# A change to a kernel

A Trainium2 kernel in raw Bass. Each change is traced through the code before it is run; then its result is given, and at the end why.

## The inputs

The reference program's inputs, by name, type and shape:

~~~text
x: float32 [8, 128, 512]
itok_B_2_6: int32 [8]
itok_Bx16_0_63: int32 [8, 16]
itok_B_207_1644: int32 [8]
condB_codebook: float32 [8]
itok_B_3_7: int32 [8]
L0_cond_W_gate: float32 [1376, 512]
L0_cond_W_up: float32 [1376, 512]
L0_cond_W_down: float32 [512, 1376]
L0_cond_A_gate: float32 [1, 16, 16, 512]
L0_cond_B_gate: float32 [1, 16, 1376, 16]
L0_cond_A_up: float32 [1, 16, 16, 512]
L0_cond_B_up: float32 [1, 16, 1376, 16]
L0_cond_A_down: float32 [1, 16, 16, 1376]
L0_cond_B_down: float32 [1, 16, 512, 16]
L1_cond_Wq: float32 [4096, 512]
L1_cond_Wk: float32 [1024, 512]
L1_cond_Wv: float32 [1024, 512]
L1_cond_Wo: float32 [512, 4096]
L1_cond_q_norm_w: float32 [128]
L1_cond_k_norm_w: float32 [128]
L1_cond_k_cache: float32 [64, 32, 8, 128]
L1_cond_v_cache: float32 [64, 32, 8, 128]
L2_cond_weight: float32 [512, 512]
L2_cond_scale_log: float32 [512, 4, 1]
L2_cond_lora_A: float32 [64, 512]
L2_cond_lora_B: float32 [512, 64]
L3_cond_weight: float32 [8, 512, 512]
~~~

## The kernel

This version passes the check below. Parts that the changes do not touch are left out, as marked.

~~~python
from contextlib import ExitStack
import numpy as np
import concourse.bass as bass
from concourse import mybir
F32 = mybir.dt.float32
F32R = mybir.dt.float32r
BF16 = mybir.dt.bfloat16
I32 = mybir.dt.int32
ALU = mybir.AluOpType
ACT = mybir.ActivationFunctionType
AX_X = mybir.AxisListType.X
P = 128
B, T, HID = 8, 128, 512
C = HID // P
F = 1376
FC = 11
FTAIL = F - (FC - 1) * P
RANK = 16
HALF = 4
HT = HALF * T
FP = FC * P
CH = FC + 1
D, HQ, HK = 128, 32, 8
REP = HQ // HK
NPP, PSIZE = 16, 32
L = NPP * PSIZE
LC = L // P
# ... lines 28 to 30 left out
QW = REP * D
QKV = QW + 2 * D
# ... lines 33 to 37 left out
SCALE = 1.0 / float(np.sqrt(D))
# ... lines 39 to 47 left out
class Unit:
    def __init__(self, turn, k):
        self.turn, self.k = turn, k
    def __add__(self, n):
        return Unit(self.turn, self.k + n)
    def exists(self):
        return self.turn is not None or 0 <= self.k < UNITS
    def back(self, n):
        return self.turn is not None or self.k >= n
    def new_head(self):
        return self.k % B == 0 and self.exists() and (self.turn is not None or self.k > 0)
    @property
    def seq(self):
        return self.k % B
    @property
    def head(self):
        return self.k // B if self.turn is None else self.turn + self.k // B
    def count(self, per, n):
        return self.k * per + n if self.turn is None else self.turn * (B * per) + (self.k * per + n)
    def heads(self, per, n):
        return (self.k // B) * per + n if self.turn is None else self.turn * per + ((self.k // B) * per + n)
def run_steps(engine, step):
    for k in range(DEPTH):
        step(Unit(None, k))
    with engine.Fori(0, HK - 1) as turn:
        for k in range(DEPTH, DEPTH + B):
            step(Unit(turn, k))
    for k in range(UNITS - B + DEPTH, UNITS + DEPTH - 1):
        step(Unit(None, k))
def staged(u, kind, c):
    n = c // 2 + 1 + (2 if kind == "out" else 0)
    return u.heads(4 * 16, 16 * n)
# ... lines 80 to 83 left out
def cond_resid_kernel(nc, ins, out):
    ctx = ExitStack()
    with ctx:
# ... lines 87 to 92 left out
        k_pages = dram("k_pages", (B, L, HK, D))
        v_pages = dram("v_pages", (B, L, HK, D))
        w2_dram = dram("w2_dram", (P, C, HID))
        sc0 = ctx.enter_context(nc.psum_tensor("sc0", [P, 2, 512], F32))
        sc1 = ctx.enter_context(nc.psum_tensor("sc1", [P, 2, 512], F32))
        ring0 = ctx.enter_context(nc.psum_tensor("ring0", [P, 512], F32))
        ring1 = ctx.enter_context(nc.psum_tensor("ring1", [P, 512], F32))
        o_ps = ctx.enter_context(nc.psum_tensor("o_ps", [P, 512], F32))
        proj_ps = ctx.enter_context(nc.psum_tensor("proj_ps", [P, 512], F32))
        score_ps = [sc0, sc1]
        ring = [ring0, ring1]
        gate_ps = [sc0[:, 0, :], sc0[:, 1, :]]
        up_ps = [sc1[:, 0, :], sc1[:, 1, :]]
        seq_ps = [o_ps[:, :], proj_ps[:, :], sc0[:, 0, :], sc1[:, 0, :]]
        down_ps = [o_ps[:, :], proj_ps[:, :]]
        x_sb = keep("x_sb", [P, B, HID])
        rope_tab = keep("rope_tab", [P, 4, B, D])
        mask = keep("mask", [P, B, KEYS], BF16)
        ident = keep("ident", [P, P])
        half_neg = keep("half_neg", [P, 8])
        idx = keep("idx", [1, B * NPP + 2 * B], I32)
# ... lines 114 to 127 stand in the diff
        blk = l0_sb("blk", [P, 2 * HT], BF16)
        tb_h = l0_sb("tb_h", [P, 3, HT], F32R)
        tb_l = l0_sb("tb_l", [P, 3, HT], F32R)
        e_sb = l0_sb("e_sb", [P, 2, HT])
        wd_raw = l0_sb("wd_raw", [P, 3, HID])
        lbd = l0_sb("lbd", [P, HID])
        wd_h = l0_sb("wd_h", [P, 2, HID], F32R)
        wd_l = l0_sb("wd_l", [P, 2, HID], F32R)
        prep = l0_sb("prep", [P, 9, HID])
        l2a = l0_sb("l2a", [LORA2, HID])
        l2b = l0_sb("l2b", [LORA2, HID])
        small = l0_sb("small", [P, 40])
        len_i = l0_sb("len_i", [P, B], I32)
        pos_i = l0_sb("pos_i", [P, B], I32)
        nw = l0_sb("nw", [P, 3, D])
        key_i = e_sb[:, 1, :].bitcast(I32)
        tb_raw = e_sb[:, 0, :]
        xT_raw = x_sb[:, HALF:, :]
        l0.close()
# ... lines 147 to 165 stand in the diff
        sq_k = l1_sb("sq_k", [P, D])
        q_cos = l1_sb("q_cos", [P, QW])
        q_sin = l1_sb("q_sin", [P, QW])
        k_cos = l1_sb("k_cos", [P, D])
        k_sin = l1_sb("k_sin", [P, D])
        qTh = l1_sb("qTh", [P, 2, QW], F32R)
        qTl = l1_sb("qTl", [P, 2, QW], F32R)
        kTh = l1_sb("kTh", [P, 2, KEYS], F32R)
        kTl = l1_sb("kTl", [P, 2, KEYS], F32R)
        p_sb = l1_sb("p_sb", [P, 6, KEYS])
        pTh = l1_sb("pTh", [P, KC, QW], F32R)
        pTl = l1_sb("pTl", [P, KC, QW], F32R)
        oTh = l1_sb("oTh", [P, QW], F32R)
        oTl = l1_sb("oTl", [P, QW], F32R)
        var = l1_sb("var", [P, 2, 8])
        rstd = l1_sb("rstd", [P, 2, 8])
        top = l1_sb("top", [P, 8])
        bias = l1_sb("bias", [P, 8])
        total = l1_sb("total", [P, 8])
        inv = l1_sb("inv", [P, 8])
# ... lines 186 to 189 left out
        w2 = l2_sb("w2", [P, C, HID])
        w3 = l2_sb("w3", [P, 2, C, HID])
# ... lines 192 to 195 left out
        ident_set iota_set blk_set const_set w2_put w2_in w2_ready delta delta_copied scale_exp w2_loaded
        t_done gate_up exp_g ln_g sigmoid gated lad_used down x1_added
        step_done ang_ready sin_ready rope_ready mask_ready x1T x1h x1l wqkv_h wqkv_l wo_h wo_l
        q_done kv_done q_copied k_copied q_sq k_sq q_ss k_ss q_var k_var q_pow k_pow
# ... lines 200 to 203 left out
        S = {n: sem(n) for n in names}
# ... lines 205 to 209 left out
        stage_in = [sem(f"stage_in_{n}") for n in range(2)]
# ... lines 211 to 214 left out
        def w_count(q):
            whole, n = divmod(q, CH)
            if q % 2 == 0:
                return (whole * (B + CH // 2 - 1) + B + n // 2) * 16
            return (whole * (CH // 2) + n // 2 + 1) * 16
        def wd_block(q):
            whole, n = divmod(q, CH)
            return whole * FC + n
        def wd_source(q):
            return lbd[:, :] if q % CH == FC else wd_raw[:, wd_block(q) % 3, :]
# ... lines 225 to 229 left out
        def _(sp):
            def load(dst, src, s):
                sp.dma_start(dst, src).then_inc(s, 16)
            load(idx[:, 0:B * NPP], ins["pages"].rearrange("(a b) n -> a (b n)", a=1), S["idx_in"])
            load(idx[:, B * NPP:B * NPP + B], ins["ad0"].rearrange("(a b) -> a b", a=1), S["idx_in"])
            load(idx[:, B * NPP + B:], ins["ad3"].rearrange("(a b) -> a b", a=1), S["idx_in"])
            load(xT_raw, ins["xT"][:, :, 0:HT], S["xT_in"])
            sp.wait_ge(S["idx_in"], 48)
            def adapter(b):
                return sp.value_load(idx[0:1, B * NPP + b:B * NPP + b + 1], min_val=0, max_val=15)
            def load_w(q):
                hf, n = divmod(q, CH)
                if q >= 2:
                    sp.wait_ge(S["w_lo"], q - 1)
# ... lines 244 to 249 left out
                if m == FC - 1:
                    sp.wait_ge(S["w_zero"], hf + 1)
# ... lines 252 to 255 left out
            def load_wd(q):
                hf, n = divmod(q, CH)
                r = wd_block(q)
                if r >= 3:
                    before = r - 3
                    sp.wait_ge(S["wd_lo"], before // FC * CH + before % FC + 1)
                if n == FC - 1:
                    sp.wait_ge(S["wd_zero"], hf + 1)
                load(wd_raw[0:rows(n), r % 3, :], ins["WdT"][n * P:n * P + rows(n), :], wd_in[r % 3])
            copied = [0]
            def copy_keys(many):
                for n in range(copied[0], min(copied[0] + many, B * NPP)):
                    b, j = divmod(n, NPP)
                    pg = sp.value_load(idx[0:1, n:n + 1], min_val=0, max_val=63)
                    load(k_pages[b, j * PSIZE:(j + 1) * PSIZE, :, :].rearrange("s h d -> s (h d)"),
                         ins["k_cache"][bass.ds(pg, 1), :, :, :].rearrange("a s h d -> (a s) (h d)"), k_page_in[b])
                copied[0] += many
# ... lines 273 to 276 left out
            sp.wait_ge(S["xl_set"], C)
            load(xT_raw, ins["xT"][:, :, HT:], S["xT_in"])
            load(x_sb[:, 0:HALF, :], ins["x"][0:HALF].rearrange("b t n -> t b n"), x_in[0])
            for b in range(B):
                load(lbd[b * RANK:(b + 1) * RANK, :],
                     ins["BdT"][bass.ds(adapter(b), 1), :, :].rearrange("a r f -> (a r) f"), S["lbd_in"])
            for q in range(4, CH):
                load_w(q)
                copy_keys(5)
            for n in range(3):
                load_wd(n)
            load_w(CH)
            load_w(CH + 1)
            for n in range(3, FC):
                load_wd(n)
                copy_keys(1)
            sp.wait_ge(S["xl_set"], 2 * C)
            load(x_sb[:, HALF:, :], ins["x"][HALF:].rearrange("b t n -> t b n"), x_in[1])
# ... lines 295 to 304 stand in the diff
            def load_k(u):
                if u.turn is None and u.k < B or u.turn is not None:
                    sp.wait_ge(k_page_in[u.seq], NPP * 16)
                if u.turn is not None or u.k >= 1:
                    sp.wait_ge(S["kcT"], u.count(1, 0))
                sp.dma_start(k_raw[:, :, :], of_head(k_pages, u)).then_inc(k_load, 16)
            def load_v(u):
                if u.turn is None and u.k < B or u.turn is not None:
                    sp.wait_ge(v_page_in[u.seq], NPP * 16)
                if u.turn is not None or u.k >= 1:
                    sp.wait_ge(S["vl_set"], u.count(1, 0))
                sp.dma_start(v_raw[:, :, :], of_head(v_pages, u)).then_inc(v_load, 16)
            def load_wqkv(u, c):
                sp.dma_start(stage[:, c % 2, :],
                             ins["Wqkv"][bass.ds(u.head, 1), :, c, :].rearrange("a p n -> (a p) n")
                             ).then_inc(stage_in[c % 2], 16)
            def load_wo(u, h):
                sp.dma_start(stage[:, h % 2, 0:HID],
# ... lines 323 to 340 stand in the diff
                        sp.wait_ge(S["wqkv_l"], u.heads(C, h + 3))
                    else:
                        sp.wait_ge(S["wo_l"], u.heads(REP, h - 1))
                    load_wo(u, h)
            def load_in(u, c):
                if u.new_head():
                    if c < 2:
                        sp.wait_ge(S["wo_l"], (u + -1).heads(REP, c + 3))
                    else:
                        sp.wait_ge(S["wqkv_l"], u.heads(C, c - 1))
                    load_wqkv(u, c)
            def step(u):
                load_out(u + -3, 3)
                load_out(u + -1, 0)
                if u.exists() and (u.turn is not None or u.k > 0):
                    load_k(u)
                load_in(u + 4, 0)
                load_out(u + -1, 1)
                if (u + -1).exists() and (u.turn is not None or u.k > 1):
                    load_v(u + -1)
# ... lines 361 to 364 left out
            run_steps(sp, step)
            sp.wait_ge(S["kv_done"], UNITS)
            load(w2[:, :, :], w2_dram, S["w2_loaded"])
            for b in range(B):
                if b >= 2:
                    sp.wait_ge(S["l3_done"], b - 1)
                a = sp.value_load(idx[0:1, B * NPP + B + b:B * NPP + B + b + 1], min_val=0, max_val=7)
                load(w3[:, b % 2, :, :], ins["W3T"][bass.ds(a, 1), :, :, :].rearrange("a p c n -> (a p) c n"), w3_load[b % 2])
            for b in range(B):
                sp.wait_ge(S["x4_added"], b + 1)
                load(out[b, :, :], x_sb[:, b, :], S["stored"])
            sp.wait_ge(S["stored"], 16 * B)
        @block.gpsimd
        def _(pool):
            pool.dma_start(len_i[:, :], ins["lens"].partition_broadcast(P)).then_inc(S["len_in"], 16)
            pool.dma_start(nw[:, 2, 0:D // 2], ins["inv_freq"].partition_broadcast(P)).then_inc(S["nw_in"], 16)
# ... lines 381 to 403 left out
            for b in range(B):
                n = B * NPP + b
# ... lines 406 to 412 left out
            def copy_values(first, last):
                for n in range(first, last):
                    b, j = divmod(n, NPP)
# ... lines 416 to 422 left out
            for g in range(C):
                if g:
                    pool.wait_ge(S["w2_put"], 16 * g)
                pool.dma_start(prep[:, 0, :], ins["W2T"][:, g, :]).then_inc(S["w2_in"], 16)
                pool.dma_start(prep[:, 1, :], ins["slT"][g, :].partition_broadcast(P)).then_inc(S["w2_in"], 16)
                copy_values(g * 2 * NPP, (g + 1) * 2 * NPP)
                pool.wait_ge(S["w2_ready"], g + 1)
                pool.dma_start(w2_dram[:, g, :], prep[:, 0, :]).then_inc(S["w2_put"], 16)
            def split_v(u):
# ... lines 432 to 434 left out
                pool.tensor_tensor(vl[:, u.k % 2, :, :], v_raw[:, :, :], vh[:, u.k % 2, :, :].bitcast(F32), ALU.subtract
                                   ).then_inc(S["vl_set"], 1)
            def turn_and_norm(u):
# ... lines 438 to 452 left out
                if u.back(1):
# ... lines 454 to 458 left out
                if u.back(2):
# ... lines 460 to 463 left out
                if u.back(2):
# ... lines 465 to 474 left out
        def _(act_e):
# ... lines 476 to 479 left out
            def group_scale(g):
# ... lines 481 to 483 left out
                act_e.activation(prep[:, 2, :], ring[1][:, :], ACT.Copy).then_inc(S["delta_copied"], 1)
                act_e.wait_ge(S["w2_in"], 32 * (g + 1))
                act_e.activation(prep[:, 1, :], prep[:, 1, :], ACT.Exp).then_inc(S["scale_exp"], 1)
            def split_x(hf):
                act_e.wait_ge(S["xT_in"], 16 * (hf + 1))
                if hf:
                    act_e.wait_ge(S["gate_up"], 2 * FC)
                for c in range(C):
                    act_e.activation(xT_h[:, c, :], xT_raw[:, c, :], ACT.Copy).then_inc(S["xh_set"], 1)
            def split_w(q):
                hf, n = divmod(q, CH)
                act_e.wait_ge(w_in[q % 2], w_count(q))
                if n == 0:
                    if hf:
                        act_e.wait_ge(S["gate_up"], 2 * (hf * FC - 1))
                    for k in range(2):
                        i = act_e.activation(w_h[:, q % 2, k, 0:C, :].rearrange("p c (b r) -> p b c r", b=B),
                                             lora_factors(q % 2)[:, k, :, :, :], ACT.Copy)
# ... lines 502 to 504 left out
                if m == 0:
                    if hf:
                        act_e.wait_ge(S["gate_up"], 2 * hf * FC)
                elif m == 1:
                    act_e.wait_ge(S["t_done"], 2 * hf + 2)
                else:
                    act_e.wait_ge(S["gate_up"], 2 * (hf * FC + m - 1))
                if q == 1:
                    act_e.wait_ge(S["lb_in"], B * 16)
                act_e.activation(w_h[:, q % 2, :, 0:C, :], w_blocks(q % 2), ACT.Copy)
                act_e.activation(w_h[:, q % 2, :, C, :], lb[:, :, m * P:(m + 1) * P], ACT.Copy).then_inc(S["w_hi"], 1)
            def high_t(hf, k):
                act_e.wait_ge(S["t_masked"], 3 * hf + k + 1)
                act_e.activation(tb_h[:, k, :], tb_raw, ACT.Copy).then_inc(S["t_hi"], 1)
            def high_act(n):
                act_e.wait_ge(S["act_f"], n + 1)
                if n == FC:
                    act_e.wait_ge(S["down"], HALF)
                act_e.activation(act_h[:, n % FC, :], e_sb[:, n % 2, :], ACT.Copy).then_inc(S["act_hi"], 1)
                if n == 0:
                    act_e.wait_ge(S["lad_in"], 2 * B * 16)
                if n >= 2:
                    act_e.wait_ge(S["lad_used"], n - 1)
                act_e.activation(lad_h[:, n % 2, :].rearrange("p (b r) -> p b r", b=B), lad[:, :, n % FC, :], ACT.Copy
                                 ).then_inc(S["lad_hi"], 1)
            def split_wd(q):
                if q % CH == FC:
                    act_e.wait_ge(S["lbd_in"], 16 * B)
                else:
                    act_e.wait_ge(wd_in[wd_block(q) % 3], 16 * (wd_block(q) // 3 + 1))
# ... lines 535 to 540 stand in the diff
                n = B * NPP + b
                a = act_e.value_load(idx[0:1, n:n + 1], min_val=0, max_val=15)
                act_e.dma_start(lb[b * RANK:(b + 1) * RANK, :, 0:F],
                                ins["BguT"][bass.ds(a, 1), :, :, :].rearrange("a r k f -> (a r) k f")).then_inc(S["lb_in"], 16)
                if b == 3:
                    split_x(0)
            split_w(0)
            split_w(1)
            high_t(0, 0)
            high_t(0, 1)
            sines()
            for hf in range(2):
                for m in range(FC):
                    n = hf * FC + m
                    if m < FC - 1:
                        split_w(hf * CH + m + 2)
                    act_e.wait_ge(S["gate_up"], 2 * n + 1)
                    if n >= 2:
# ... lines 559 to 561 left out
                    if n == 1:
                        act_e.wait_ge(S["key_copied"], 1)
                    e = e_sb[:, n % 2, :]
                    act_e.activation(e, gate_ps[n % 2], ACT.Exp, scale=-1.0).then_inc(S["exp_g"], 1)
                    if m:
                        high_act(n - 1)
                    act_e.wait_ge(S["exp_g"], n + 1)
                    act_e.activation(e, e, ACT.Ln, bias=1.0).then_inc(S["ln_g"], 1)
                    act_e.wait_ge(S["ln_g"], n + 1)
                    act_e.activation(e, e, ACT.Exp, scale=-1.0).then_inc(S["sigmoid"], 1)
                    if m == 3:
                        group_scale(2 * hf)
                high_act(hf * FC + FC - 1)
                split_wd(hf * CH)
                split_wd(hf * CH + 1)
                high_t(hf, 2)
                for k in range(2, CH):
# ... lines 579 to 584 stand in the diff
                    if hf == 0 and k == 7:
                        split_w(CH + 1)
                        high_t(1, 0)
                        high_t(1, 1)
            for b in range(B):
# ... lines 590 to 605 stand in the diff
            def new_wo(u, h):
                if u.new_head():
                    split_wo(u, h)
            def exp(u, h):
                if not u.exists():
                    return
                act_e.wait_ge(S["biased"], u.count(REP, h + 1))
                if h == 0 and u.back(1):
                    act_e.wait_ge(S["inverted"], u.count(REP, 0))
                act_e.activation(p_sb[:, p_slot(u, h), :], p_sb[:, p_slot(u, h), :], ACT.Exp, bias=bias[:, h:h + 1],
                                 scale=rstd[:, u.k % 2, h:h + 1], accum_out=total[:, h:h + 1]
                                 ).then_inc(S["exped"], 1)
            def normalise(u, h):
                if not u.exists():
                    return
                act_e.wait_ge(S["inverted"], u.count(REP, h + 1))
                act_e.activation(p_sb[:, p_slot(u, h), :], p_sb[:, p_slot(u, h), :], ACT.Copy,
                                 scale=inv[:, h:h + 1]).then_inc(S["normed_s"], 1)
            def high_pt(u, c):
# ... lines 625 to 627 left out
                if u.back(1):
                    act_e.wait_ge(S["pv"], u.count(KC, c + 1 - KC))
                act_e.activation(pTh[:, c, :], ring[c % 2][:, :], ACT.Copy).then_inc(S["pth"], 1)
            def high_v(u):
# ... lines 632 to 634 left out
                if u.back(2):
                    act_e.wait_ge(S["pv"], (u + -2).count(KC, KC))
                act_e.activation(vh[:, u.k % 2, :, :], v_raw[:, :, :], ACT.Copy).then_inc(S["vh_set"], 1)
            def high_o(u):
# ... lines 639 to 641 left out
                if u.back(1):
                    act_e.wait_ge(S["y"], u.count(1, 0))
                act_e.activation(oTh[:, :], o_ps[:, :], ACT.Copy).then_inc(S["oh"], 1)
            def copy_q(u):
# ... lines 646 to 648 left out
                if u.back(1):
                    act_e.wait_ge(S["qcos"], u.count(1, 0))
                    act_e.wait_ge(S["qsin"], u.count(2, 0))
                act_e.activation(q_sb[:, :], proj_ps[:, :], ACT.Copy).then_inc(S["q_copied"], 1)
            def square_q(u):
# ... lines 654 to 656 left out
                if u.back(1):
                    act_e.wait_ge(S["q_ss"], u.count(1, 0))
                act_e.activation(sq_q[:, :], q_sb[:, :], ACT.Square).then_inc(S["q_sq"], 1)
            def copy_k(u):
                if not u.exists():
                    return
                act_e.wait_ge(S["kv_done"], u.count(1, 1))
                if u.back(1):
                    act_e.wait_ge(S["kcos"], u.count(1, 0))
                    act_e.wait_ge(S["ksin"], u.count(2, 0))
                act_e.activation(k_sb[:, :], proj_ps[:, 0:D], ACT.Copy).then_inc(S["k_copied"], 1)
            def high_new_v(u):
                if not u.exists():
                    return
                act_e.wait_ge(S["kv_done"], u.count(1, 1))
                if u.back(4):
                    act_e.wait_ge(S["pv"], (u + -4).count(KC, KC))
                act_e.activation(vnh[:, u.k % 4, :], proj_ps[:, D:2 * D], ACT.Copy).then_inc(S["vnh_set"], 1)
            def square_k(u):
# ... lines 676 to 678 left out
                if u.back(1):
                    act_e.wait_ge(S["k_ss"], u.count(1, 0))
                act_e.activation(sq_k[:, :], k_sb[:, :], ACT.Square).then_inc(S["k_sq"], 1)
            def slot_free(u):
                if u.back(2):
                    act_e.wait_ge(S["score"], (u + -2).count(REP, REP))
            def high_cached_k(u):
                if not u.exists():
                    return
                slot_free(u)
                act_e.wait_ge(S["kcT"], u.count(1, 1))
                act_e.activation(kTh[:, u.k % 2, 0:L], ring[1][:, :], ACT.Copy).then_inc(S["kch"], 1)
            def high_q(u):
                if not u.exists():
                    return
                slot_free(u)
                act_e.wait_ge(S["qT"], u.count(1, 1))
                act_e.activation(qTh[:, u.k % 2, :], ring[0][:, :], ACT.Copy).then_inc(S["qh"], 1)
            def high_new_k(u):
                if not u.exists():
                    return
# ... lines 700 to 709 stand in the diff
                exp(u + -2, 1)
                high_q(u + -1)
                new_wqkv(u, 2)
                high_new_k(u + -1)
                exp(u + -2, 2)
                new_wqkv(u, 3)
                new_wo(u + -2, 0)
                exp(u + -2, 3)
                normalise(u + -2, 1)
                normalise(u + -2, 2)
                new_wo(u + -2, 1)
                copy_q(u)
                high_pt(u + -2, 0)
                high_pt(u + -2, 1)
                exp(u + -1, 0)
                copy_k(u)
                high_pt(u + -2, 2)
                high_new_v(u)
                new_wqkv(u + 1, 0)
                square_k(u)
                high_pt(u + -2, 3)
                new_wo(u + -2, 2)
                high_pt(u + -2, 4)
                square_q(u)
# ... lines 734 to 739 stand in the diff
                if b >= 2:
                    act_e.wait_ge(S["l2_done"], b - 1)
                act_e.activation(x2T[:, b % 2, :, :], ring[0][:, :].rearrange("p (c t) -> p c t", c=C),
                                 ACT.Copy).then_inc(S["x2T_copied"], 1)
                act_e.wait_ge(S["x3T_done"], b + 1)
                if b >= 2:
                    act_e.wait_ge(S["l3_done"], b - 1)
                act_e.activation(x3T[:, b % 2, :, :], ring[1][:, :].rearrange("p (c t) -> p c t", c=C),
                                 ACT.Copy).then_inc(S["x3T_copied"], 1)
        @block.tensor
        def _(pe):
            mm = nc.tensor.matmul
            pe.wait_ge(S["ident_set"], 2)
            def delta(g):
                if g:
                    pe.wait_ge(S["delta_copied"], g)
                else:
# ... lines 757 to 765 left out
            def lora_in(hf):
                q = hf * CH
# ... lines 768 to 778 left out
            def gate_up(n):
                hf, m = divmod(n, FC)
                q = hf * CH + m + 1
                pe.wait_ge(S["w_hi"], q + 1)
                pe.wait_ge(S["w_lo"], q + 1)
                for k, bank in enumerate((gate_ps, up_ps)):
# ... lines 785 to 792 left out
                    three(bank[n % 2], [((w_h[:, q % 2, k, C, :], w_l[:, q % 2, k, C, :]), (tb_h[:, k, :], tb_l[:, k, :]))],
                          False, True).then_inc(S["gate_up"], 1)
            def lora_down(n):
# ... lines 796 to 800 left out
                i = three(ring[0][:, :], [((lad_h[:, n % 2, :], lad_l[:, n % 2, :]), (act_h[:, m, :], act_l[:, m, :]))],
                          m == 0, m == FC - 1)
                i.then_inc(S["lad_used"], 1)
            def down(hf, k):
                q = hf * CH + k
# ... lines 806 to 813 left out
                for j in range(HALF):
                    ts = slice(j * T, (j + 1) * T)
                    a = (act_h[:, k, ts], act_l[:, k, ts]) if k < FC else (tb_h[:, 2, ts], tb_l[:, 2, ts])
                    i = three(seq_ps[j], [(a, (wd_h[:, q % 2, :], wd_l[:, q % 2, :]))], k == 0, k == FC)
                    if k == FC:
                        i.then_inc(S["down"], 1)
# ... lines 820 to 822 left out
            for hf in range(2):
                for m in range(FC):
                    n = hf * FC + m
                    gate_up(n)
# ... lines 827 to 833 left out
                for k in range(CH):
                    down(hf, k)
# ... lines 836 to 844 left out
            def project(u, cols, width, name):
# ... lines 846 to 850 left out
                for c in range(C):
                    if cols == 0 and b == 0:
                        pe.wait_ge(S["wqkv_h"], u.heads(C, c + 1))
                        pe.wait_ge(S["wqkv_l"], u.heads(C, c + 1))
                    for a, w in ((xh, wh), (xh, wl), (xl, wh)):
# ... lines 856 to 858 left out
            def project_q(u):
                if not u.exists():
                    return
                if u.back(3):
# ... lines 863 to 869 left out
            def project_kv(u):
# ... lines 871 to 873 left out
                project(u, QW, 2 * D, "kv_done")
            def scores(u, h):
                if not u.exists():
                    return
                hs = slice(h * D, (h + 1) * D)
# ... lines 879 to 882 left out
                if h >= 2 or u.back(1):
# ... lines 884 to 905 left out
            def attend(u, c):
# ... lines 907 to 909 left out
                if c == 0:
                    pe.wait_ge(S["vl_set"], u.count(1, 1))
                    pe.wait_ge(S["vnl_set"], u.count(1, 1))
                    if u.back(1):
                        pe.wait_ge(S["ol"], u.count(1, 0))
                if c < LC:
# ... lines 916 to 921 left out
            def output(u):
# ... lines 923 to 932 left out
                for h in range(REP):
                    if u.seq == 0:
                        pe.wait_ge(S["wo_h"], u.heads(REP, h + 1))
                        pe.wait_ge(S["wo_l"], u.heads(REP, h + 1))
                    hs = slice(h * D, (h + 1) * D)
                    for a, w in ((oTh, woh), (oTh, wol), (oTl, woh)):
# ... lines 939 to 941 left out
            def transpose_keys(u):
# ... lines 943 to 945 left out
                if u.back(2):
# ... lines 947 to 951 left out
                for c in range(LC):
                    i = nc.tensor.transpose(ring[1][:, c * P:(c + 1) * P], k_raw[:, c, :], ident[:, :])
                i.then_inc(S["kcT"], 1)
            def transpose_queries(u):
# ... lines 956 to 958 left out
                if u.back(2):
# ... lines 960 to 1025 left out
        def _(dve):
# ... lines 1027 to 1044 left out
            def reduce_angles(n):
# ... lines 1046 to 1049 left out
                then(v.tensor_scalar(turns, turns, ROUND, None, ALU.subtract))
# ... lines 1051 to 1055 left out
            def split_x(hf):
                for c in range(C):
                    dve.wait_ge(S["xh_set"], C * hf + c + 1)
                    v.tensor_tensor(xT_l[:, c, :], xT_raw[:, c, :], xT_h[:, c, :].bitcast(F32), ALU.subtract
                                    ).then_inc(S["xl_set"], 1)
            def split_w(q):
                hf, n = divmod(q, CH)
                dve.wait_ge(S["w_hi"], q + 1)
                if n == 0:
                    for k in range(2):
                        i = v.tensor_tensor(w_l[:, q % 2, k, 0:C, :].rearrange("p c (b r) -> p b c r", b=B),
                                            lora_factors(q % 2)[:, k, :, :, :],
                                            w_h[:, q % 2, k, 0:C, :].rearrange("p c (b r) -> p b c r", b=B).bitcast(F32),
                                            ALU.subtract)
# ... lines 1070 to 1072 left out
                v.tensor_tensor(w_l[:, q % 2, :, C, :], lb[:, :, m * P:(m + 1) * P], w_h[:, q % 2, :, C, :].bitcast(F32),
                                ALU.subtract)
                v.tensor_tensor(w_l[:, q % 2, :, 0:C, :], w_blocks(q % 2), w_h[:, q % 2, :, 0:C, :].bitcast(F32),
                                ALU.subtract).then_inc(S["w_lo"], 1)
# ... lines 1077 to 1079 left out
            def mask_t(hf, k):
# ... lines 1081 to 1087 left out
                v.tensor_tensor(tb_raw, ring[k % 2][:, :], blk[:, hf * HT:(hf + 1) * HT], ALU.mult
                                ).then_inc(S["t_masked"], 1)
                dve.wait_ge(S["t_hi"], 3 * hf + k + 1)
                v.tensor_tensor(tb_l[:, k, :], tb_raw, tb_h[:, k, :].bitcast(F32), ALU.subtract).then_inc(S["t_lo"], 1)
            def split_wd(q):
                dve.wait_ge(S["wd_hi"], q + 1)
                v.tensor_tensor(wd_l[:, q % 2, :], wd_source(q), wd_h[:, q % 2, :].bitcast(F32), ALU.subtract
                                ).then_inc(S["wd_lo"], 1)
                if q % CH == FC - 4:
# ... lines 1097 to 1136 left out
            def weight2(g, part):
# ... lines 1138 to 1150 left out
                        v.tensor_scalar(leaf[n], norm, t, code[:, 2 * n + 1:2 * n + 2], ALU.is_gt, ALU.mult)
                        then(v.tensor_scalar(tmp, norm, t, code[:, 2 * n:2 * n + 1], ALU.is_le, ALU.mult))
                        then(v.tensor_tensor(leaf[n], leaf[n], tmp, ALU.add))
                elif part == 3:
                    for t, low, high in ((1, 0, 1), (5, 2, 3), (3, 0, 2)):
                        then(v.tensor_scalar(tmp, norm, thr[:, t:t + 1], None, ALU.is_gt))
                        then(v.copy_predicated(leaf[low], tmp.bitcast(I32), leaf[high]))
                elif part == 4:
                    then(v.tensor_tensor(tmp, leaf[0], norm, ALU.subtract))
                    then(v.tensor_tensor(tmp, tmp, norm, ALU.add))
                    then(v.tensor_tensor(tmp, tmp, scale, ALU.mult))
                    v.tensor_tensor(w, tmp, delta, ALU.add).then_inc(S["w2_ready"], 1)
            def low_act(n):
                dve.wait_ge(S["act_hi"], n + 1)
                v.tensor_tensor(act_l[:, n % FC, :], e_sb[:, n % 2, :], act_h[:, n % FC, :].bitcast(F32), ALU.subtract
                                ).then_inc(S["act_lo"], 1)
                dve.wait_ge(S["lad_hi"], n + 1)
# ... lines 1168 to 1173 stand in the diff
                    if m < FC - 1:
                        split_w(hf * CH + m + 2)
                    if m:
                        low_act(n - 1)
                    e = e_sb[:, n % 2, :]
                    dve.wait_ge(S["sigmoid"], n + 1)
                    v.tensor_tensor(e, gate_ps[n % 2], e, ALU.mult).then_inc(S["gated"], 1)
                    dve.wait_ge(S["gated"], n + 1)
                    dve.wait_ge(S["gate_up"], 2 * n + 2)
                    v.tensor_tensor(e, up_ps[n % 2], e, ALU.mult).then_inc(S["act_f"], 1)
                    if n == 0:
                        masks()
                    elif n == 1:
                        rotary_tables()
                    elif n == 2:
                        codebook()
                    if 4 <= m < 9:
                        weight2(2 * hf, m - 4)
                low_act(hf * FC + FC - 1)
                split_wd(hf * CH)
                split_wd(hf * CH + 1)
# ... lines 1195 to 1200 stand in the diff
                        split_w(CH)
                        split_x(1)
                    if hf == 0 and k == 7:
                        split_w(CH + 1)
                        mask_t(1, 0)
                        mask_t(1, 1)
                dve.wait_ge(x_in[hf], 16)
                for j in range(HALF):
                    b = hf * HALF + j
                    dve.wait_ge(S["down"], b + 1)
                    v.tensor_tensor(x_sb[:, b, :], x_sb[:, b, :], seq_ps[j], ALU.add).then_inc(S["x1_added"], 1)
            for b in range(B):
# ... lines 1213 to 1226 stand in the diff
            def new_wo(u, h):
                if u.new_head():
                    split_wo(u, h)
            def mask_max(u, h):
                if not u.exists():
                    return
                dve.wait_ge(S["score"], u.count(REP, h + 1))
                ago = 2 if h < 2 else 1
                if u.back(ago):
                    dve.wait_ge(S["pt"], (u + -ago).count(KC, KC))
                dve.sem_inc(S["max_begun"], 1)
                v.tensor_tensor_reduce(out=p_sb[:, p_slot(u, h), :].rearrange("p (s k) -> p s k", s=2),
                                       in0=score_ps[h % 2][:, :, 0:SPLIT],
                                       in1=mask[:, u.seq, :].rearrange("p (s k) -> p s k", s=2),
                                       scale=1.0, scalar=LOWEST, op0=ALU.add, op1=ALU.max,
                                       accum_out=top[:, h:h + 1]).then_inc(S["topped"], 1)
                dve.wait_ge(S["topped"], u.count(REP, h + 1))
                if h == 0:
                    dve.wait_ge(S["q_pow"], u.count(1, 1))
                if u.back(1):
# ... lines 1247 to 1249 left out
            def invert(u, h):
# ... lines 1251 to 1253 left out
                if (h == 1 or h == 2) and u.back(1):
# ... lines 1255 to 1262 left out
            def low_pt(u, c):
# ... lines 1264 to 1266 left out
                v.tensor_tensor(pTl[:, c, :], ring[c % 2][:, :], pTh[:, c, :].bitcast(F32), ALU.subtract
                                ).then_inc(S["ptl"], 1)
            def low_o(u):
# ... lines 1270 to 1272 left out
                v.tensor_tensor(oTl[:, :], o_ps[:, :], oTh[:, :].bitcast(F32), ALU.subtract).then_inc(S["ol"], 1)
# ... lines 1274 to 1278 left out
            def cos_q(u):
# ... lines 1280 to 1282 left out
                if u.back(1):
                    dve.wait_ge(S["qT"], u.count(1, 0))
                v.tensor_tensor(q_cos[:, :].rearrange("p (h d) -> p h d", h=REP),
                                q_sb[:, :].rearrange("p (h d) -> p h d", h=REP),
                                rope_tab[:, 0, u.seq, :].unsqueeze(1).to_broadcast([P, REP, D]),
                                ALU.mult).then_inc(S["qcos"], 1)
            def mean_square_q(u):
# ... lines 1290 to 1293 left out
                if u.back(2):
# ... lines 1295 to 1298 left out
                v.tensor_scalar(var[:, par, 0:REP], var[:, par, 0:REP], 1.0 / D, EPS, ALU.mult, ALU.add
                                ).then_inc(S["q_var"], 1)
            def low_cached_k(u):
# ... lines 1302 to 1304 left out
                v.tensor_tensor(kTl[:, u.k % 2, 0:L], ring[1][:, :], kTh[:, u.k % 2, 0:L].bitcast(F32), ALU.subtract
                                ).then_inc(S["kcl"], 1)
            def cos_k(u):
# ... lines 1308 to 1310 left out
                if u.back(1):
                    dve.wait_ge(S["knT"], u.count(1, 0))
                v.tensor_tensor(k_cos[:, :], k_sb[:, :], rope_tab[:, 2, u.seq, :], ALU.mult).then_inc(S["kcos"], 1)
            def mean_square_k(u):
# ... lines 1315 to 1318 left out
                if u.back(2):
# ... lines 1320 to 1322 left out
                v.tensor_scalar(var[:, par, REP:REP + 1], var[:, par, REP:REP + 1], 1.0 / D, EPS, ALU.mult, ALU.add
                                ).then_inc(S["k_var"], 1)
            def low_new_v(u):
# ... lines 1326 to 1328 left out
                v.tensor_tensor(vnl[:, u.k % 4, :], proj_ps[:, D:2 * D], vnh[:, u.k % 4, :].bitcast(F32), ALU.subtract
# ... lines 1330 to 1335 left out
                v.tensor_tensor(k_cos[:, :], k_cos[:, :], k_sin[:, :], ALU.add).then_inc(S["ksum"], 1)
            def scale_k(u):
                if not u.exists():
                    return
                dve.wait_ge(S["ksum"], u.count(1, 1))
                dve.wait_ge(S["k_pow"], u.count(1, 1))
                v.tensor_scalar(k_cos[:, :], k_cos[:, :], rstd[:, u.k % 2, REP:REP + 1], None, ALU.mult
                                ).then_inc(S["krope"], 1)
            def low_q(u):
                if not u.exists():
                    return
                dve.wait_ge(S["qh"], u.count(1, 1))
                v.tensor_tensor(qTl[:, u.k % 2, :], ring[0][:, :], qTh[:, u.k % 2, :].bitcast(F32), ALU.subtract
                                ).then_inc(S["ql"], 1)
            def low_new_k(u):
                if not u.exists():
                    return
# ... lines 1353 to 1362 stand in the diff
                normalise(u + -2, 0)
                invert(u + -2, 3)
                new_wo(u + -2, 0)
                normalise(u + -2, 3)
                mask_max(u + -1, 0)
                new_wo(u + -2, 1)
                mask_max(u + -1, 1)
                low_pt(u + -2, 0)
                low_pt(u + -2, 1)
                cos_q(u)
                cos_k(u)
                low_pt(u + -2, 2)
                invert(u + -1, 0)
                low_new_v(u)
                new_wqkv(u + 1, 0)
                low_pt(u + -2, 3)
                mean_square_k(u)
# ... lines 1380 to 1409 left out
def kernel(**inputs):
# ... lines 1411 to 1423 left out
    wq = g["L1_cond_Wq"].T.reshape(HID, HK, QW)
    wk = g["L1_cond_Wk"].T.reshape(HID, HK, D)
    wv = g["L1_cond_Wv"].T.reshape(HID, HK, D)
    arrays = {
        "x": g["x"],
        "xT": blocks(g["x"].reshape(B * T, HID).T),
# ... lines 1430 to 1434 left out
        "inv_freq": _np.float32(1.0) / _np.power(10000.0, _np.arange(0, D, 2) / D).astype(_np.float32),
# ... lines 1436 to 1444 left out
        "WoT": g["L1_cond_Wo"].T.reshape(HK, REP, D, HID).transpose(0, 2, 1, 3),
# ... lines 1446 to 1459 left out
    out = nc.dram_tensor("out", (B, T, HID), F32, kind="ExternalOutput").ap()
# ... lines 1461 to 1463 left out
~~~

## The check

Each version is built for the chip and then run in the instruction-level simulator with its race detector on. The run must end, and the outputs must be finite and agree with the reference within bounds. A version can fail by a data race, a semaphore race, a deadlock, NaN or inf, wrong values, a read of memory that it has not written, or a refusal by the build. The simulator fills memory that was never written with NaN and refuses most reads of bytes that still belong to an earlier tile. The race detector takes semaphore waits and drains, with what follows from them, as order. Queue order serves between TensorE's matmuls and transposes, except in the row-tile case below; on another engine it does not order a compute instruction's write after an earlier compute instruction's read, whatever the distance. It also counts as data races, when nothing orders them, two engines on one PSUM bank and 32-partition quadrant, reads included; two matmuls from different row tiles of one tiling mode into one bank and quadrant; and two Pool instructions in which different Q7 cores both read or both write the same 16 partitions, the cores being counted from each operand's start partition. A wait on an engine's compute instruction covers its earlier compute instructions. Most reads of SBUF or PSUM bytes last written under another tensor's name are refused, padding included.

## Change 1, to the kernel above

~~~diff
--- before.py
+++ after.py
@@ -114,14 +114,14 @@
         l0 = ExitStack()
         def l0_sb(name, shape, dt=F32):
             return l0.enter_context(nc.sbuf_tensor(name, shape, dt))
-        act_h = l0_sb("act_h", [P, FC, HT], F32R)
-        act_l = l0_sb("act_l", [P, FC, HT], F32R)
         xT_h = l0_sb("xT_h", [P, C, HT], F32R)
         xT_l = l0_sb("xT_l", [P, C, HT], F32R)
         w_raw = l0_sb("w_raw", [P, 2, 2 * C * P])
         w_h = l0_sb("w_h", [P, 2, 2, C + 1, P], F32R)
         w_l = l0_sb("w_l", [P, 2, 2, C + 1, P], F32R)
         lb = l0_sb("lb", [P, 2, FP])
+        act_h = l0_sb("act_h", [P, FC, HT], F32R)
+        act_l = l0_sb("act_l", [P, FC, HT], F32R)
         lad = l0_sb("lad", [P, B, FC, RANK])
         lad_h = l0_sb("lad_h", [P, 2, P], F32R)
         lad_l = l0_sb("lad_l", [P, 2, P], F32R)
@@ -147,19 +147,19 @@
         l1 = ExitStack()
         def l1_sb(name, shape, dt=F32):
             return l1.enter_context(nc.sbuf_tensor(name, shape, dt))
+        stage = l1_sb("stage", [P, 2, QKV])
+        wh = l1_sb("wh", [P, C, QKV], F32R)
+        wl = l1_sb("wl", [P, C, QKV], F32R)
+        woh = l1_sb("woh", [P, REP, HID], F32R)
+        wol = l1_sb("wol", [P, REP, HID], F32R)
+        k_raw = l1_sb("k_raw", [P, LC, D])
+        v_raw = l1_sb("v_raw", [P, LC, D])
         xh = l1_sb("xh", [P, B, C, T], F32R)
         xl = l1_sb("xl", [P, B, C, T], F32R)
-        wh = l1_sb("wh", [P, C, QKV], F32R)
-        wl = l1_sb("wl", [P, C, QKV], F32R)
-        stage = l1_sb("stage", [P, 2, QKV])
-        k_raw = l1_sb("k_raw", [P, LC, D])
-        v_raw = l1_sb("v_raw", [P, LC, D])
         vh = l1_sb("vh", [P, 2, LC, D], F32R)
         vl = l1_sb("vl", [P, 2, LC, D], F32R)
         vnh = l1_sb("vnh", [P, 4, D], F32R)
         vnl = l1_sb("vnl", [P, 4, D], F32R)
-        woh = l1_sb("woh", [P, REP, HID], F32R)
-        wol = l1_sb("wol", [P, REP, HID], F32R)
         q_sb = l1_sb("q_sb", [P, QW])
         k_sb = l1_sb("k_sb", [P, D])
         sq_q = l1_sb("sq_q", [P, QW])
@@ -295,10 +295,6 @@
             for q in range(CH + 2, 2 * CH):
                 load_w(q)
                 copy_keys(5)
-            for n in range(FC):
-                load_wd(CH + n)
-                copy_keys(1)
-            copy_keys(B * NPP)
             def of_head(pages, u):
                 v = pages[u.seq, :, :, :].rearrange("(c p) h d -> p c (h d)", p=P)
                 return v[:, :, bass.ds(u.head * D, D)]
@@ -323,18 +319,28 @@
                              ins["WoT"][bass.ds(u.head, 1), :, h, :].rearrange("a p n -> (a p) n")
                              ).then_inc(stage_in[h % 2], 16)
             first = Unit(None, 0)
-            sp.wait_ge(S["down"], B)
-            sp.wait_ge(S["w2_put"], 16 * C)
-            for c in range(2):
-                load_wqkv(first, c)
-            load_k(first)
-            for c in range(2, C):
-                sp.wait_ge(S["wqkv_l"], c - 1)
-                load_wqkv(first, c)
-            load_v(first)
-            for h in range(REP):
-                sp.wait_ge(S["wqkv_l" if h < 2 else "wo_l"], h + 3 if h < 2 else h - 1)
-                load_wo(first, h)
+            for n in range(FC):
+                load_wd(CH + n)
+                copy_keys(1)
+                if n == 2:
+                    sp.wait_ge(S["gate_up"], 4 * FC)
+                    load_wqkv(first, 0)
+                    load_wqkv(first, 1)
+                    load_k(first)
+                if n == 4:
+                    for c in (2, 3):
+                        sp.wait_ge(S["wqkv_l"], c - 1)
+                        load_wqkv(first, c)
+                    load_v(first)
+                if n == 6:
+                    for h in (0, 1):
+                        sp.wait_ge(S["wqkv_l"], h + 3)
+                        load_wo(first, h)
+                if n == 8:
+                    for h in (2, 3):
+                        sp.wait_ge(S["wo_l"], h - 1)
+                        load_wo(first, h)
+            copy_keys(B * NPP)
             def load_out(u, h):
                 if u.new_head():
                     if h < 2:
@@ -535,6 +541,16 @@
                 if q >= 2:
                     act_e.wait_ge(S["wd_used"], q - 1)
                 act_e.activation(wd_h[:, q % 2, :], wd_source(q), ACT.Copy).then_inc(S["wd_hi"], 1)
+            def split_wqkv(u, c):
+                if c == 0 and u.back(1):
+                    act_e.wait_ge(S["kv_done"], u.count(1, 0))
+                act_e.wait_ge(stage_in[c % 2], staged(u, "in", c))
+                act_e.activation(wh[:, c, :], stage[:, c % 2, :], ACT.Copy).then_inc(S["wqkv_h"], 1)
+            def split_wo(u, h):
+                if h == 0 and u.back(1):
+                    act_e.wait_ge(S["y"], u.count(1, 0))
+                act_e.wait_ge(stage_in[h % 2], staged(u, "out", h))
+                act_e.activation(woh[:, h, :], stage[:, h % 2, 0:HID], ACT.Copy).then_inc(S["wo_h"], 1)
             act_e.wait_ge(S["idx_in"], 48)
             act_e.wait_ge(S["zero_set"], 1)
             for b in range(B):
@@ -579,6 +595,11 @@
                     split_wd(hf * CH + k)
                     if k == 2:
                         group_scale(2 * hf + 1)
+                    if hf and 3 <= k < 11:
+                        if k < 7:
+                            split_wqkv(Unit(None, 0), k - 3)
+                        else:
+                            split_wo(Unit(None, 0), k - 7)
                     if hf == 0 and k == 3:
                         split_w(CH)
                         split_x(1)
@@ -590,16 +611,6 @@
                 act_e.wait_ge(S["x1T"], b + 1)
                 act_e.activation(xh[:, b, :, :], ring[b % 2][:, :].rearrange("p (c t) -> p c t", c=C),
                                  ACT.Copy).then_inc(S["x1h"], 1)
-            def split_wqkv(u, c):
-                if c == 0 and u.back(1):
-                    act_e.wait_ge(S["kv_done"], u.count(1, 0))
-                act_e.wait_ge(stage_in[c % 2], staged(u, "in", c))
-                act_e.activation(wh[:, c, :], stage[:, c % 2, :], ACT.Copy).then_inc(S["wqkv_h"], 1)
-            def split_wo(u, h):
-                if h == 0 and u.back(1):
-                    act_e.wait_ge(S["y"], u.count(1, 0))
-                act_e.wait_ge(stage_in[h % 2], staged(u, "out", h))
-                act_e.activation(woh[:, h, :], stage[:, h % 2, 0:HID], ACT.Copy).then_inc(S["wo_h"], 1)
             def new_wqkv(u, c):
                 if u.new_head():
                     split_wqkv(u, c)
@@ -700,10 +711,6 @@
                 slot_free(u)
                 act_e.wait_ge(S["knT"], u.count(1, 1))
                 act_e.activation(kTh[:, u.k % 2, L:KEYS], ring[1][:, 0:T], ACT.Copy).then_inc(S["knh"], 1)
-            for c in range(C):
-                split_wqkv(Unit(None, 0), c)
-            for h in range(REP):
-                split_wo(Unit(None, 0), h)
             def step(u):
                 high_v(u + -2)
                 high_o(u + -3)
@@ -734,6 +741,7 @@
                 new_wqkv(u + 1, 1)
                 high_cached_k(u)
                 new_wo(u + -2, 3)
+            act_e.wait_ge(S["w2_put"], 16 * C)
             run_steps(act_e, step)
             for b in range(B):
                 act_e.wait_ge(S["x2T_done"], b + 1)
@@ -1168,6 +1176,14 @@
                 v.tensor_tensor(lad_l[:, n % 2, :].rearrange("p (b r) -> p b r", b=B), lad[:, :, n % FC, :],
                                 lad_h[:, n % 2, :].rearrange("p (b r) -> p b r", b=B).bitcast(F32), ALU.subtract
                                 ).then_inc(S["lad_lo"], 1)
+            def split_wqkv(u, c):
+                dve.wait_ge(S["wqkv_h"], u.heads(C, c + 1))
+                v.tensor_tensor(wl[:, c, :], stage[:, c % 2, :], wh[:, c, :].bitcast(F32), ALU.subtract
+                                ).then_inc(S["wqkv_l"], 1)
+            def split_wo(u, h):
+                dve.wait_ge(S["wo_h"], u.heads(REP, h + 1))
+                v.tensor_tensor(wol[:, h, :], stage[:, h % 2, 0:HID], woh[:, h, :].bitcast(F32), ALU.subtract
+                                ).then_inc(S["wo_l"], 1)
             for hf in range(2):
                 for m in range(FC):
                     n = hf * FC + m
@@ -1195,6 +1211,11 @@
                 mask_t(hf, 2)
                 for k in range(2, CH):
                     split_wd(hf * CH + k)
+                    if hf and 3 <= k < 11:
+                        if k < 7:
+                            split_wqkv(Unit(None, 0), k - 3)
+                        else:
+                            split_wo(Unit(None, 0), k - 7)
                     if k % 2 == 0 and k < 11:
                         weight2(2 * hf + 1, k // 2 - 1)
                     if hf == 0 and k == 3:
@@ -1213,14 +1234,6 @@
                 dve.wait_ge(S["x1h"], b + 1)
                 v.tensor_tensor(xl[:, b, :, :], ring[b % 2][:, :].rearrange("p (c t) -> p c t", c=C),
                                 xh[:, b, :, :].bitcast(F32), ALU.subtract).then_inc(S["x1l"], 1)
-            def split_wqkv(u, c):
-                dve.wait_ge(S["wqkv_h"], u.heads(C, c + 1))
-                v.tensor_tensor(wl[:, c, :], stage[:, c % 2, :], wh[:, c, :].bitcast(F32), ALU.subtract
-                                ).then_inc(S["wqkv_l"], 1)
-            def split_wo(u, h):
-                dve.wait_ge(S["wo_h"], u.heads(REP, h + 1))
-                v.tensor_tensor(wol[:, h, :], stage[:, h % 2, 0:HID], woh[:, h, :].bitcast(F32), ALU.subtract
-                                ).then_inc(S["wo_l"], 1)
             def new_wqkv(u, c):
                 if u.new_head():
                     split_wqkv(u, c)
@@ -1353,10 +1366,6 @@
                 dve.wait_ge(S["knh"], u.count(1, 1))
                 v.tensor_tensor(kTl[:, u.k % 2, L:KEYS], ring[1][:, 0:T], kTh[:, u.k % 2, L:KEYS].bitcast(F32), ALU.subtract
                                 ).then_inc(S["knl"], 1)
-            for c in range(C):
-                split_wqkv(Unit(None, 0), c)
-            for h in range(REP):
-                split_wo(Unit(None, 0), h)
             def step(u):
                 mean_square_q(u + -1)
                 invert(u + -2, 2)
~~~

### Trace

1. Hunks in order.
   - `act_h`, `act_l` move behind `lb` in the l0 region.
   - In l1, `stage`, `wh`, `wl`, `woh`, `wol`, `k_raw`, `v_raw` move to the front, before `xh`.
   - SP: the half-1 `load_wd` loop moves below the helpers. The head-0 loads of `stage`, `k_raw` and `v_raw` go inside it at n = 2, 4, 6, 8, behind `gate_up >= 4 * FC`. The waits on `down >= B` and `w2_put >= 16 * C` go.
   - ACT: `split_wqkv`/`split_wo` are defined earlier and called in half 1 at k = 3..10. The old calls go, and `w2_put` is waited on before `run_steps`.
   - DVE: the same move of both helpers and calls.

2. Old layout in bytes per partition, from the l0 base: `xT_h` 0–8192, `xT_l` –16384, `w_raw` –24576, `w_h` –34816, `w_l` –45056, `lb` –56320, `act_h` –78848, `act_l` –101376, `lad` –107008, `lad_h`/`lad_l` –109056, `blk` –111104, `tb_h`/`tb_l` –123392, `e_sb` –127488, `wd_raw` –133632, `lbd` –135680, `wd_h` –139776, `wd_l` –143872, `prep` –162304, `l2a` –164352, `l2b` –166400. The same tensors are only permuted, so totals do not change.

3. New l1 layout: `stage` 0–6144, `wh` –18432, `wl` –30720, `woh` –38912, `wol` –47104, `k_raw` –49152, `v_raw` –51200, `xh` –67584, `xl` –83968. The seven early tensors end at 51200, inside `lb` and short of `act_h` at 56320. They overlay only `xT_h`, `xT_l`, `w_raw`, `w_h`, `w_l` and part of `lb`.

4. Are those six tensors dead at `gate_up >= 44`? Each n adds two increments, from `.then_inc(S["gate_up"], 1)` for two banks, so 22 passes give 44. That covers all gate and up matmuls and the earlier `lora_in` ones. PE first waits `w_hi` and `w_lo` at `q + 1`, up to 24. The DVE increment of `w_lo` sits on the second subtraction, and a wait on it covers the one that reads `lb`. ACT's `w_hi` likewise sits after its `w_raw` reads. `load_w` through q = 23 is issued by SP before this point and consumed. The reads of `xT_h` by DVE precede PE's use. All six are dead.

5. Does the order reach the new writers on ACT and DVE, where queue order does not put a write behind an earlier read? ACT writes `wh` after `wait_ge(stage_in[c % 2], ...)`. That DMA was issued after SP's wait on 44, which follows PE, which follows `w_hi`/`w_lo`. DVE writes `wl` after `wqkv_h`, so it inherits the same chain. For `wol` at 38912–47104 over `w_l` and `lb`, the chain is again `wo_h` from `stage_in`. Closed.

6. Can SP and the splitters block each other? Half-1 block r needs `wd_lo` of block r-3. n = 0,1,2 give r = 11,12,13 and need `wd_lo` 9,10,11, all from half 0. Then the wait on 44 needs only half-1 gate work, whose `load_w` transfers are already queued. Pool's groups are fed by `w2_ready` and do not involve SP.
   n = 3: q = 15, r = 14, before = 11, `wd_lo >= 13`. n = 4: q = 16, `wd_lo >= 14`. Both come from splits of q = 12, 13.

7. Waits inside n = 4: `wqkv_l >= 1` needs k = 3, hence `split_wd(15)`, loaded at n = 3, and stage slot 0. `wqkv_l >= 2` needs k = 4, hence `split_wd(16)`, loaded at n = 4 before the wait. n = 6: `wqkv_l >= 3` and `>= 4` need k = 5, 6, so q = 17, 18, loaded at n = 5, 6. n = 8: `wo_l >= 1` and `>= 2` need k = 7, 8, so q = 19, 20, loaded at n = 7, 8. The last calls at k = 9, 10 need q = 21, 22, sent at n = 9, 10, and wo tiles 2, 3 sent at n = 8. k = 11 uses `lbd`, whose loads were all issued early. For n = 10, `wd_zero >= 2` follows the DVE branch at `q % CH == 7`, which is q = 19, also ahead. No cycle.

8. Do page waits inside the loop block? `load_k(first)` waits `k_page_in[0] >= 256`. The printed `copy_keys` calls issue 40 + 8 + 50 = 98 pages before, and sequence 0 is the first 16. `load_v(first)` waits on Pool's values for sequence 0; `copy_values(0, 32)` comes at g = 0 before the `w2_ready` wait. Lines 416–422 are left out, but nothing printed there depends on SP. The remaining pages are issued by `copy_keys(1)` in the loop and by the trailing `copy_keys(B * NPP)`, bounded by `min`.

9. Semaphore counts: `staged` gives 16, 16, 32, 32 for c = 0..3 and 48, 48, 64, 64 for h = 0..3. Slot reuse waits `wqkv_l >= c - 1`, then `h + 3`, then `wo_l >= h - 1`, so DVE has consumed the slot and ACT has passed the earlier count. The Trainium skill's DMA page warns that two DMAs in flight on one semaphore can satisfy each other's counts; here each increment set is fully observed before the next on that semaphore is issued. `Unit(None, 0).back(1)` is false, so no wait on `kv_done` or `y` arises early.

10. What did `down >= B` protect? SP's early destinations are only those of step 3; `act_h`/`act_l`, still read by down, start at 56320. `xh` does reach into `act_h`, yet ACT writes it after `x1T`, which follows the finished down results and `x1_added`. `xl` follows `x1h`. The step tensors come later still, after all of `x1T`.

11. What did `w2_put >= 16 * C` protect? Pool's DMA reads `prep[:, 0, :]` at 143872–145920. The l1 sizes after `xl` give `vh`/`vl` –92160, `vnh`/`vnl` –96256, `q_sb` through `sq_k` –101376, `q_cos` to `k_sin` –106496, `qTh`/`qTl` –114688, `kTh`/`kTl` –124928, `p_sb` –140288, `pTh` –150528, `pTl` –160768. DVE may fill `p_sb` without that wait, but `p_sb` ends 3584 bytes before `prep`. Only `pTh` covers the DMA's bytes, and ACT writes it after the new `act_e.wait_ge(S["w2_put"], 16 * C)`. `pTl` is DVE's, after `pth`, and touches no DMA-read bytes. The final `w2_dram` load on SP sits behind `kv_done >= UNITS`; those projections need ACT's step output, so the order follows transitively.
    The wait ends: `w2_ready` 4 comes at k = 10 part 4, independent of ACT's steps.

12. Operands and names: the moved instructions keep their engines and SBUF operands. `stage` is written in full (768 columns) before reading, `wh` before `wl`, `woh` before `wol`. No PSUM bank is newly touched, so down's use of `o_ps`, `proj_ps`, `sc0`, `sc1` meets nothing. `first`, `load_k`, `load_wo` and `of_head` are defined before the merged loop, and the helpers before their calls.

13. Weighing: no fault was found. The riskiest new access is the early `stage`/`wh`/`wol` writing over gate weights while down runs, closed by `sp.wait_ge(S["gate_up"], 4 * FC)` together with the layout ending at 51200. The second is `pTh` over `prep`, closed by ACT's `w2_put` wait. Residual doubt lies in the left-out PE lines. A pass is forecast.

Verdict before the run: it passes the check (chance of passing: 88 in 100).

### Result

The version passed the check.

## Why change 1 passed

A near version failed with a data race:

~~~text
RaceCondition: Single-core race (core 0)
WRITE(pTh) without proper synchronization with prior op READ(prep) that updates w2_put to 64, but this WRITE only waited on w2_put >= 48. The prior op is SDMA packets on SWDGE queue 0 (qPoolDynamic) engines 0,1,2,3,4,5,6,7,8,9,10,11,12,13,14,15 (#162 on engine 0).
Prior Instruction I-4637 :  PL DMACopy wait:S[w2_ready]>=4 out=[dt.float32@w2_dram_set+1536:[[2048, 128], [1, 512]]] in=[dt.float32@prep_set:[[4608, 128], [1, 512]]] queue=qPoolDynamic mode=Copy oob_is_err=True cce_op=AluOpType.bypass single_packet=False ant_dge_precooked=False  update:S[w2_put]+=16
[cut]
~~~

From that version to this one:

~~~diff
--- before.py
+++ after.py
@@ -742,4 +742,5 @@
                 high_cached_k(u)
                 new_wo(u + -2, 3)
+            act_e.wait_ge(S["w2_put"], 16 * C)
             run_steps(act_e, step)
             for b in range(B):
~~~

The easiest break was the dropped `sp.wait_ge(S["w2_put"], 16 * C)`. SP used to take it before the first loads, so every later attention write on ACT followed it through the DMA and split chain. In the new layout, with five key chunks, `pTh` spans bytes 140288 to 150528 from the region base. `prep` starts at 143872, and its row 0, the source of Pool's last `w2_dram[:, g, :]` DMA, ends at 145920.

The near version lacks only `act_e.wait_ge(S["w2_put"], 16 * C)`. Its message names exactly this pair: READ(prep) brings `w2_put` to 64, and WRITE(pTh) was ordered only after 48. The 48 is likely Pool's own `pool.wait_ge(S["w2_put"], 16 * g)` at g = 3, inherited through later semaphores. The added ACT wait asks for 64 before `run_steps`, ahead of every `high_pt`.

The other removed wait, `down >= B`, is replaced by `sp.wait_ge(S["gate_up"], 4 * FC)`. The seven early tensors end at 51200 and `act_h` starts at 56320, so `down` still reads untouched operands. The deciding rule comes from the message and the check: a compute instruction's write over bytes that a DMA still reads must be ordered behind that DMA by a wait or a drain, or by what follows from them; here that is the wait for its full completion count. The Trainium skill's DMA page likewise takes only the full count as completion.

On a chip. No chip run of this version is shown, and a pass in the simulator leaves that open.

The trace in hindsight. The forecast was right. Step 11 decided it: it found `pTh` over the DMA's `prep` bytes and the ACT wait that closes it, which is the pair in the near version's message.

Step 2 is false in its label: "Old layout in bytes per partition, from the l0 base: `xT_h` 0–8192". Those offsets are the new layout; in the old one `act_h` held 0–22528 and `xT_h` began at 45056. Later steps use the offsets as new, so nothing else falls. The other recounted numbers hold: 44, 98 printed page copies before the merged loop, the 3584-byte gap. Step 11's clause "DVE may fill `p_sb` without that wait" is loose: DVE has no such wait of its own, but `mask_max` waits for `score`, whose operands ACT writes in its steps after the `w2_put` wait. The byte gap was not needed there, and the conclusion stands.

Step 7's `wd_zero` claim and step 10's order through `x1T` rested on left-out lines. The pass settles both for the simulator only.

To carry over. When tensors of a later phase are reordered over an earlier phase's memory and a blanket wait is removed, compute the byte ranges and check that each overlay of a DMA's source, old or new, is written by a compute instruction only behind that DMA's completion, as by a wait for its full count.
